# A change to a kernel

A Trainium2 kernel in Tile for eight cores. Each change is traced through the code before it is run; then its result is given, and at the end why.

## The inputs

From the reference program:

~~~python
kernel_name = 'mk_seq_postln_d1_jaxref_r8_d5901f'
_drawn_inputs = setup_float32
def setup_float32(seed: int=0):
    np.random.seed(seed)
    _w = jnp.asarray
    def _L0_attn_setup():
        import jax, jax.numpy as jnp
        import numpy as np
        import math
        B, T, C = (2, 256, 256)
        NH, L = (16, 128)
        key = jax.random.key(0)
        ks = jax.random.split(key, 7)
        s = 0.02
        return {'x': jax.random.normal(ks[0], (B, T, C), dtype=jnp.float32), 'W_lat': jax.random.normal(ks[1], (C, L), dtype=jnp.float32) * s, 'b_lat': jnp.zeros((L,), dtype=jnp.float32), 'W_d': jax.random.normal(ks[2], (C, NH * L), dtype=jnp.float32) * s, 'b_d': jnp.zeros((NH * L,), dtype=jnp.float32), 'W_proj': jax.random.normal(ks[3], (NH * L, C), dtype=jnp.float32) * s, 'b_proj': jnp.zeros((C,), dtype=jnp.float32)}
    _L0_attn_in = _L0_attn_setup()
    def _L0_ffn_setup():
        import jax, jax.numpy as jnp
        import numpy as np
        B, S, D, DFF = (4, 512, 256, 1024)
        CAPACITY_FACTOR = 0.5
        K = int(CAPACITY_FACTOR * S)
        key = jax.random.key(0)
        ks = jax.random.split(key, 5)
        hidden_states = jax.random.normal(ks[0], (B, S, D), dtype=jnp.float32)
        router_weight = jax.random.normal(ks[1], (D,), dtype=jnp.float32) * 0.02
        router_bias = jnp.zeros((1,), dtype=jnp.float32)
        w1 = jax.random.normal(ks[2], (D, DFF), dtype=jnp.float32) * (1.0 / np.sqrt(D))
        b1 = jnp.zeros((DFF,), dtype=jnp.float32)
        w2 = jax.random.normal(ks[3], (DFF, D), dtype=jnp.float32) * (1.0 / np.sqrt(DFF))
        b2 = jnp.zeros((D,), dtype=jnp.float32)
        return {'hidden_states': hidden_states, 'router_weight': router_weight, 'router_bias': router_bias, 'w1': w1, 'b1': b1, 'w2': w2, 'b2': b2}
    _L0_ffn_in = _L0_ffn_setup()
    _d = {'L0_attn_x': _L0_attn_in['x'], 'L0_attn_W_lat': _L0_attn_in['W_lat'], 'L0_attn_b_lat': _L0_attn_in['b_lat'], 'L0_attn_W_d': _L0_attn_in['W_d'], 'L0_attn_b_d': _L0_attn_in['b_d'], 'L0_attn_W_proj': _L0_attn_in['W_proj'], 'L0_attn_b_proj': _L0_attn_in['b_proj'], 'L0_ffn_router_weight': _L0_ffn_in['router_weight'], 'L0_ffn_router_bias': _L0_ffn_in['router_bias'], 'L0_ffn_w1': _L0_ffn_in['w1'], 'L0_ffn_b1': _L0_ffn_in['b1'], 'L0_ffn_w2': _L0_ffn_in['w2'], 'L0_ffn_b2': _L0_ffn_in['b2']}
    _x0 = _d['L0_attn_x']
    _d['L0_attn_x'] = jax.random.normal(jax.random.fold_in(jax.random.key(0), 1), (2, 512, 256), dtype=_x0.dtype)
    del _x0
    return _d
def setup_float32(seed=0):
    import zlib
    import numpy as np
    out = dict(_drawn_inputs(seed))
    spreads = {'L0_attn_b_lat': (0.0, 0.1),
     'L0_attn_b_d': (0.0, 2.0),
     'L0_attn_b_proj': (0.0, 0.1),
     'L0_ffn_b1': (0.0, 0.596),
     'L0_ffn_b2': (0.0, 0.411)}
    factors = {'L0_attn_W_d': 6.639}
    for name, (base, spread) in spreads.items():
        noise = np.random.default_rng([zlib.crc32(name.encode()), seed]).standard_normal(out[name].shape)
        drawn = base * np.exp(spread * noise) if base else spread * noise
        out[name] = jnp.asarray(drawn.astype(out[name].dtype))
    for name, factor in factors.items():
        out[name] = (out[name] * factor).astype(out[name].dtype)
    return out
def setup_inputs():
    return {k: jnp.asarray(v).astype(jnp.bfloat16) for k, v in setup_float32(0).items()}
~~~

## The kernel

This version passes the check below.

~~~python
import math
import ml_dtypes
import numpy as np
import concourse.bass as bass
from concourse import mybir
BF = mybir.dt.bfloat16
F32 = mybir.dt.float32
I32 = mybir.dt.int32
ALU = mybir.AluOpType
ACT = mybir.ActivationFunctionType
SCALE = 1.0 / math.sqrt(128.0)
TINY = float(np.finfo(np.float32).tiny)
EPS = 1e-5
SAFE = 1e15
def input_shard_spec():
    return {"L0_attn_x": ("core_a", None, None)}
def kernel(tc, ins, outs):
    nc = tc.nc
    x, w_lat, b_lat = ins["L0_attn_x"], ins["L0_attn_W_lat"], ins["L0_attn_b_lat"]
    w_d, b_d = ins["L0_attn_W_d"], ins["L0_attn_b_d"]
    w_proj, b_proj = ins["L0_attn_W_proj"], ins["L0_attn_b_proj"]
    rw, rb = ins["L0_ffn_router_weight"], ins["L0_ffn_router_bias"]
    w1, b1, w2, b2 = ins["L0_ffn_w1"], ins["L0_ffn_b1"], ins["L0_ffn_w2"], ins["L0_ffn_b2"]
    out = outs[0]
    groups = [list(range(8))]
    NT = 224 + 32 + 6
    tab = np.zeros((8, 128, NT), np.float32)
    s = np.arange(128)[:, None]
    j = np.arange(32)[None, :]
    for pid in range(8):
        c = pid % 4
        tab[pid, :, 96:128] = s == 4 * j + c
        tab[pid, :, 224:256] = (s - 4 * j) <= c
        tab[pid, :, 256] = c
        tab[pid, :, 257:261] = pid // 4
    tab_d = nc.inline_tensor(tab.astype(ml_dtypes.bfloat16).reshape(8 * 128, NT), name="tab")
    eye_d = nc.inline_tensor(np.eye(128, dtype=np.float32).astype(ml_dtypes.bfloat16), name="eye")
    pid_a = nc.scalar.partition_id()
    with (
        tc.manual_schedule(),
        tc.sbuf_pool(name="const", bufs=1) as cp,
        tc.sbuf_pool(name="work", bufs=1) as wp,
        tc.sbuf_pool(name="ring", bufs=2) as rp,
        tc.psum_pool(name="ps", bufs=1) as pp,
    ):
        def bank(name, shape, dt=F32):
            return pp.tile([128] + shape, dt, name=name)
        x_sb = cp.tile([128, 4, 256], BF, name="x_sb")
        nc.sync.dma_start(out=x_sb[:], in_=x[0].rearrange("(k s) d -> s k d", s=128))
        ident = cp.tile([128, 128], BF, name="ident")
        nc.sync.dma_start(out=ident[:], in_=eye_d[:, :])
        wl = cp.tile([128, 2, 128], BF, name="wl")
        nc.sync.dma_start(out=wl[:], in_=w_lat.rearrange("(k p) l -> p k l", p=128))
        tb = cp.tile([128, NT], BF, name="tb")
        nc.scalar.dma_start(out=tb[:], in_=tab_d[bass.ds(pid_a * 128, 128), :])
        brow = cp.tile([32, 128], BF, name="brow")
        nc.gpsimd.dma_start(out=brow[0:16, :], in_=b_d.rearrange("(h l) -> h l", l=128))
        nc.gpsimd.dma_start(out=brow[16:17, :], in_=b_lat.rearrange("(o l) -> o l", o=1))
        wd = cp.tile([128, 2, 2048], BF, name="wd")
        wd_src = w_d.rearrange("(k p) n -> p k n", p=128)
        nc.sync.dma_start(out=wd[:, :, 0:512], in_=wd_src[:, :, 0:512])
        nc.sync.dma_start(out=wd[:, :, 512:1024], in_=wd_src[:, :, 512:1024])
        nc.sync.dma_start(out=wd[:, :, 1024:2048], in_=wd_src[:, :, 1024:2048])
        wpj = cp.tile([128, 16, 256], BF, name="wpj")
        wp_src = w_proj.rearrange("(h p) n -> p h n", p=128)
        nc.sync.dma_start(out=wpj[:, 0:8, :], in_=wp_src[:, 0:8, :])
        nc.sync.dma_start(out=wpj[:, 8:16, :], in_=wp_src[:, 8:16, :])
        w1s = cp.tile([128, 2, 1024], BF, name="w1s")
        nc.sync.dma_start(out=w1s[:], in_=w1.rearrange("(k p) n -> p k n", p=128))
        w2s = cp.tile([128, 8, 256], BF, name="w2s")
        nc.sync.dma_start(out=w2s[:], in_=w2.rearrange("(k p) n -> p k n", p=128))
        def sel(k):
            return tb[:, 96 - 32 * k : 224 - 32 * k]
        mask = tb[:, 224:256]
        dum = cp.tile([128, 512], BF, name="dum")
        nc.vector.memset(dum[:], 0.0)
        d1 = cp.tile([128, 1], F32, name="d1")
        nc.vector.memset(d1[:], 0.0)
        nc.scalar.activation(d1[:], d1[:], ACT.Exp)
        def spin(n, w=512):
            pw = bank("yt", [512])
            for _ in range(n):
                nc.tensor.matmul(pw[:, 0:w], lhsT=dum[:, 0:128], rhs=dum[:, 0:w], start=True, stop=True)
        spin(24, 128)
        ones = cp.tile([128, 128], BF, name="ones")
        nc.vector.memset(ones[:], 1.0)
        kaug = cp.tile([128, 4, 129], BF, name="kaug")
        nc.vector.memset(kaug[:, :, 128:129], 1.0)
        PT = []
        for i in range(2):
            t = cp.tile([128, 4 * 544], BF, name=f"PT{i}")
            (nc.vector if i == 0 else nc.gpsimd).memset(t[:], 0.0)
            PT.append(t)
        rowb = cp.tile([128, 1536], BF, name="rowb")
        nc.gpsimd.memset(rowb[:], 0.0)
        nc.gpsimd.dma_start(out=rowb[0:1, 0:256], in_=b_proj.rearrange("(o l) -> o l", o=1))
        nc.gpsimd.dma_start(out=rowb[0:1, 256:512], in_=b2.rearrange("(o l) -> o l", o=1))
        nc.gpsimd.dma_start(out=rowb[0:1, 512:1536], in_=b1.rearrange("(o l) -> o l", o=1))
        rwb = cp.tile([128, 256], BF, name="rwb")
        nc.gpsimd.dma_start(out=rwb[:], in_=rw.rearrange("(o d) -> o d", o=1).broadcast_to([128, 256]))
        rwm = cp.tile([128, 1], F32, name="rwm")
        rwc = cp.tile([128, 256], F32, name="rwc")
        rbb = cp.tile([128, 1], BF, name="rbb")
        nc.gpsimd.dma_start(out=rbb[:], in_=rb.rearrange("(o d) -> o d", o=1).broadcast_to([128, 1]))
        eye = cp.tile([128, 128], F32, name="eye")
        nc.gpsimd.tensor_copy(eye[:], ident[:])
        tok = wp.tile([128, 4, 128], I32, name="tok")
        nc.gpsimd.iota(tok[:], [[1, 4], [-4, 128]], base=0, channel_multiplier=4)
        tokf = wp.tile([128, 4, 128], F32, name="tokf")
        nc.gpsimd.tensor_copy(tokf[:], tok[:])
        cf = wp.tile([128, 1], F32, name="cf")
        nc.gpsimd.tensor_copy(cf[:], tb[:, 256:257])
        bm = wp.tile([128, 4, 1], I32, name="bm")
        nc.gpsimd.tensor_copy(bm[:], tb[:, 257:261].unsqueeze(2))
        eps_t = wp.tile([128, 4, 128], F32, name="eps_t")
        nc.gpsimd.tensor_scalar(eps_t[:], tokf[:], cf[:, 0:1], TINY, ALU.is_lt, ALU.mult)
        qtok = wp.tile([128, 512], I32, name="qtok")
        nc.gpsimd.iota(qtok[:], [[1, 512]], base=0, channel_multiplier=-4)
        epsc = cp.tile([128, 2], F32, name="epsc")
        nc.gpsimd.memset(epsc[:, 0:1], EPS)
        nc.gpsimd.memset(epsc[:, 1:2], 0.25 * EPS)
        xT = cp.tile([128, 2, 4, 128], BF, name="xT")
        xqT = cp.tile([128, 2, 128], BF, name="xqT")
        for k in range(2):
            px = bank("sA" if k == 0 else "sB", [4, 128], BF)
            for b in range(4):
                nc.tensor.transpose(px[:, b, :], x_sb[:, b, 128 * k : 128 * (k + 1)], ident[:])
            if k == 0:
                nc.scalar.copy(xT[:, k, :, :], px[:])
                pxq = bank("yA", [2, 128])
                for kk in range(2):
                    for b in range(4):
                        nc.tensor.matmul(
                            pxq[:, kk, 32 * b : 32 * b + 32],
                            lhsT=x_sb[:, b, 128 * kk : 128 * (kk + 1)],
                            rhs=tb[:, 96:128],
                            start=True,
                            stop=True,
                        )
                nc.vector.tensor_copy(xqT[:], pxq[:])
            else:
                nc.vector.tensor_copy(xT[:, k, :, :], px[:])
        pb = bank("yB", [32], BF)
        nc.tensor.transpose(pb[:, 0:17], brow[0:17, :], ident[0:17, 0:17])
        bcol = cp.tile([128, 17], F32, name="bcol")
        nc.vector.tensor_copy(bcol[:], pb[:, 0:17])
        qT = cp.tile([128, 16, 128], BF, name="qT")
        def emit_q(g):
            pq = bank("q", [4, 128])
            for hh in range(4):
                h = 4 * g + hh
                for k in range(2):
                    nc.tensor.matmul(
                        pq[:, hh, :], lhsT=wd[:, k, 128 * h : 128 * (h + 1)], rhs=xqT[:, k, :], start=k == 0, stop=k == 1
                    )
            nc.vector.tensor_tensor(
                qT[:, 4 * g : 4 * g + 4, :],
                pq[:],
                bcol[:, 4 * g : 4 * g + 4].unsqueeze(2).broadcast_to([128, 4, 128]),
                ALU.add,
            )
        emit_q(0)
        kT = cp.tile([128, 4, 128], BF, name="kT")
        pk = bank("sC", [4, 128])
        for k in range(2):
            nc.tensor.matmul(pk[:], lhsT=wl[:, k, :], rhs=xT[:, k, :, :], start=k == 0, stop=k == 1)
        nc.scalar.activation(kT[:], pk[:], ACT.Identity, bias=bcol[:, 16:17])
        def emit_s(g):
            q4 = qT[:, 4 * g : 4 * g + 4, :]
            pt = PT[g % 2]
            sA = bank("sA", [4, 128])
            sB = bank("sB", [4, 96])
            sC = bank("sC", [384])
            sC2 = sC[:, 0:256].rearrange("p (h m) -> p h m", h=4)
            sC3 = sC[:, 256:384].rearrange("p (h m) -> p h m", h=4)
            dst = [sA[:], sB[:], sC2, sC3]
            for k in range(4):
                nc.tensor.matmul(dst[k], lhsT=kT[:, k, :], rhs=q4[:, :, 32 * k : 128], start=True, stop=True)
            for k in range(4):
                o = pt[:, 512 * k : 512 * k + 512].rearrange("p (h m) -> p h m", h=4)[:, :, 32 * k : 128]
                nc.scalar.activation(o, dst[k], ACT.Exp, scale=SCALE)
        def emit_mask(g):
            pt = PT[g % 2]
            dg = (
                pt[:].rearrange("p (k w) -> p k w", w=544)[:, :, 0:512].rearrange("p k (h m) -> p k h m", m=128)[:, :, :, 0:32]
            )
            nc.vector.tensor_tensor(dg, dg, mask.unsqueeze(1).unsqueeze(1).broadcast_to([128, 4, 4, 32]), ALU.mult)
        rd = cp.tile([128, 16, 1], F32, name="rd")
        YN = {}
        YT = {}
        def emit_av(g):
            pt = PT[g % 2]
            for half in range(2):
                h0 = 4 * g + 2 * half
                py = bank("yA" if half == 0 else "yB", [2, 129])
                for hh in range(2):
                    for k in range(4):
                        o = 512 * k + 128 * (2 * half + hh)
                        nc.tensor.matmul(py[:, hh, :], lhsT=pt[:, o : o + 128], rhs=kaug[:, k, :], start=k == 0, stop=k == 3)
                nc.vector.reciprocal(rd[:, h0 : h0 + 2, :], py[:, :, 128:129])
                yn = rp.tile([128, 2, 128], BF, name=f"yn{half}")
                nc.vector.tensor_tensor(yn[:], py[:, :, 0:128], rd[:, h0 : h0 + 2, :].broadcast_to([128, 2, 128]), ALU.mult)
                YN[g, half] = yn
        def emit_tr(g):
            yt = rp.tile([128, 4, 128], BF, name="yt")
            YT[g] = yt
            if g == 3:
                for half in range(2):
                    pyt = bank("yt" if half == 0 else "yB", [2, 128], BF)
                    yn = YN.pop((g, half))
                    for hh in range(2):
                        nc.tensor.transpose(pyt[:, hh, :], yn[:, hh, :], ident[:])
                    (nc.scalar.copy if half == 0 else nc.vector.tensor_copy)(yt[:, 2 * half : 2 * half + 2, :], pyt[:])
                return
            pyt = bank("yt", [4, 128], BF)
            for half in range(2):
                yn = YN.pop((g, half))
                for hh in range(2):
                    nc.tensor.transpose(pyt[:, 2 * half + hh, :], yn[:, hh, :], ident[:])
            nc.scalar.copy(yt[:], pyt[:])
        emit_s(0)
        pka = bank("yB", [4, 128], BF)
        for b in range(4):
            nc.tensor.transpose(pka[:, b, :], kT[:, b, :], ident[:])
        nc.vector.tensor_copy(kaug[:, :, 0:128], pka[:])
        emit_q(1)
        po = bank("acc", [256])
        for b in range(4):
            nc.tensor.matmul(po[:], lhsT=sel(b), rhs=x_sb[:, b, :], start=b == 0, stop=False)
        def emit_proj(g):
            yt = YT.pop(g)
            for hh in range(4):
                nc.tensor.matmul(po[:], lhsT=yt[:, hh, :], rhs=wpj[:, 4 * g + hh, :], start=False, stop=g == 3 and hh == 3)
        emit_mask(0)
        for g in range(4):
            if g == 3:
                nc.vector.scalar_tensor_tensor(rwc[:], rwb[:], 1.0 / 256.0, rwb[:], ALU.mult, ALU.bypass, accum_out=rwm[:])
                nc.vector.tensor_scalar(rwc[:], rwb[:], rwm[:, 0:1], None, ALU.subtract)
            if g < 3:
                emit_s(g + 1)
            if g < 2:
                emit_q(g + 2)
            if g > 0:
                emit_tr(g - 1)
            if g < 3:
                emit_mask(g + 1)
            emit_av(g)
            if g > 0:
                emit_proj(g - 1)
        nc.scalar.activation(d1[:], epsc[:, 0:1], ACT.Sqrt)
        emit_tr(3)
        ok1 = wp.tile([128, 16, 1], F32, name="ok1")
        nc.vector.tensor_scalar(ok1[:], rd[:], SAFE, None, ALU.is_gt)
        ok2 = wp.tile([128, 16, 1], F32, name="ok2")
        okc = wp.tile([128, 1], F32, name="okc")
        nc.vector.scalar_tensor_tensor(ok2[:], rd[:], SAFE, ok1[:], ALU.is_lt, ALU.mult, accum_out=okc[:])
        okb = wp.tile([128, 1], BF, name="okb")
        nc.vector.tensor_copy(okb[:], okc[:])
        pok = bank("sC", [1])
        nc.tensor.matmul(pok[:], lhsT=ones[:], rhs=okb[:], start=True, stop=True)
        oki = wp.tile([128, 1], I32, name="oki")
        nc.vector.tensor_copy(oki[:], pok[:])
        nc.tensor.matmul(po[:], lhsT=ones[:], rhs=rowb[:, 0:256], start=False, stop=False)
        emit_proj(3)
        fs = bank("sA", [512])
        ft = bank("sB", [4, 128], BF)
        fy = bank("sC", [128])
        n_ok = nc.values_load(
            oki[0:1, 0:1],
            min_val=0,
            max_val=2048,
            skip_runtime_bounds_check_because="a count of 128 x 16 flags",
        )
        with tc.If(n_ok < 2048):
            fm = wp.tile([128, 4, 128], F32, name="fm")
            nc.vector.memset(fm[:], 0.0)
            fe = wp.tile([128, 512], F32, name="fe")
            fp = wp.tile([128, 512], BF, name="fp")
            fpt = wp.tile([128, 4, 128], BF, name="fpt")
            fyt = wp.tile([128, 128], BF, name="fyt")
            fx = wp.tile([128, 4], F32, name="fx")
            nc.vector.tensor_scalar(fe[:], qtok[:], cf[:, 0:1], -1e38, ALU.is_gt, ALU.mult)
            for b in range(4):
                nc.tensor.matmul(po[:], lhsT=sel(b), rhs=x_sb[:, b, :], start=b == 0, stop=False)
            nc.tensor.matmul(po[:], lhsT=ones[:], rhs=rowb[:, 0:256], start=False, stop=True)
            fmf = fm[:].rearrange("p k s -> p (k s)")
            with tc.For_i(0, 16, hint_engines=()) as h:
                q1 = qT[:, bass.ds(h, 1), :].rearrange("p o m -> p (o m)")
                w1h = wpj[:, bass.ds(h, 1), :].rearrange("p o n -> p (o n)")
                nc.tensor.matmul(fs[:], lhsT=q1, rhs=kT[:].rearrange("p k s -> p (k s)"), start=True, stop=True)
                nc.vector.tensor_tensor(fmf, fs[:], fe[:], ALU.add)
                nc.vector.reduce_max(fx[:, 0:1], fmf, axis=mybir.AxisListType.X)
                nc.vector.tensor_scalar(fx[:, 1:2], fx[:, 0:1], -SCALE, None, ALU.mult)
                nc.scalar.activation(fp[:], fmf, ACT.Exp, bias=fx[:, 1:2], scale=SCALE, accum_out=fx[:, 2:3])
                nc.vector.reciprocal(fx[:, 3:4], fx[:, 2:3])
                nc.vector.tensor_scalar(fp[:], fp[:], fx[:, 3:4], None, ALU.mult)
                for b in range(4):
                    nc.tensor.transpose(ft[:, b, :], fp[:, 128 * b : 128 * (b + 1)], ident[:])
                nc.vector.tensor_copy(fpt[:], ft[:])
                for b in range(4):
                    nc.tensor.matmul(fy[:], lhsT=kaug[:, b, 0:128], rhs=fpt[:, b, :], start=b == 0, stop=b == 3)
                nc.vector.tensor_copy(fyt[:], fy[:])
                nc.tensor.matmul(po[:], lhsT=fyt[:], rhs=w1h, start=False, stop=True, skip_group_check=True)
            nc.scalar.activation(d1[:], epsc[:, 0:1], ACT.Sqrt)
        ph = [bank(n, [2, 128]) for n in ("sA", "sB", "sC", "q")]
        for f in range(8):
            nc.tensor.matmul(
                ph[f // 2][:, f % 2, :], lhsT=rowb[:, 512 + 128 * f : 640 + 128 * f], rhs=ones[:], start=f % 2 == 0, stop=False,
                skip_group_check=True,
            )
        pf = bank("yA", [256])
        nc.tensor.matmul(pf[:], lhsT=ones[:], rhs=rowb[:, 256:512], start=True, stop=False)
        spin(3)
        def rstd(var, i, name, between=None):
            v = wp.tile([128, 1], F32, name=name + "_v")
            nc.scalar.activation(v[:], var, ACT.Sqrt, bias=epsc[:, i : i + 1])
            if between:
                between()
            r = wp.tile([128, 1], F32, name=name + "_r")
            nc.vector.reciprocal(r[:], v[:])
            return r
        st = wp.tile([128, 6], F32, name="st")
        nc.vector.bn_stats(st[:], po[:])
        mv = wp.tile([128, 2], F32, name="mv")
        nc.vector.bn_aggr(mv[:], st[:])
        junk = wp.tile([128, 256], F32, name="junk")
        dot = wp.tile([128, 1], F32, name="dot")
        def emit_dot():
            nc.vector.scalar_tensor_tensor(junk[:], po[:], 1.0, rwc[:], ALU.mult, ALU.mult, accum_out=dot[:])
        rs = rstd(mv[:, 1:2], 0, "r1", emit_dot)
        nc.scalar.activation(d1[:], rs[:], ACT.Gelu_apprx_tanh)
        sc = wp.tile([128, 1], F32, name="sc")
        nc.vector.tensor_tensor(sc[:], dot[:], rs[:], ALU.mult)
        allsc = wp.tile([128, 8, 1], F32, name="allsc")
        with tc.collective(replica_groups=groups, shared_outs=[allsc[:]], sems=1) as cc:
            inc = cc.remote_dma_broadcast_einops(allsc[:], sc[:], remote_sem=cc.sems[0], repeat="R p f -> S p R f")
            cc.wait_inc(cc.sems[0], inc, acquire=[allsc[:]])
        x1b = wp.tile([128, 256], BF, name="x1b")
        x1T = wp.tile([128, 2, 128], BF, name="x1T")
        px = bank("yt", [2, 128], BF)
        for k in range(2):
            d = slice(128 * k, 128 * (k + 1))
            nc.vector.tensor_scalar(x1b[:, d], po[:, d], mv[:, 0:1], rs[:, 0:1], ALU.subtract, ALU.mult)
        for k in range(2):
            nc.tensor.transpose(px[:, k, :], x1b[:, 128 * k : 128 * (k + 1)], ident[:])
        nc.vector.tensor_copy(x1T[:], px[:])
        scw = wp.tile([128, 128], F32, name="scw")
        nc.scalar.activation(scw[:], dum[:, 0:128], ACT.Identity, bias=sc[:, 0:1])
        x1 = wp.tile([128, 256], F32, name="x1")
        nc.vector.tensor_scalar(x1[:], po[:], mv[:, 0:1], rs[:, 0:1], ALU.subtract, ALU.mult)
        z = wp.tile([128, 1], F32, name="z")
        nc.vector.tensor_scalar(z[:], sc[:], rbb[:, 0:1], 0.5, ALU.add, ALU.mult)
        h1 = wp.tile([128, 8, 128], BF, name="h1")
        for i in range(4):
            for f in range(2 * i, 2 * i + 2):
                for k in range(2):
                    nc.tensor.matmul(
                        ph[i][:, f % 2, :], lhsT=w1s[:, k, 128 * f : 128 * (f + 1)], rhs=x1T[:, k, :], start=False,
                        stop=k == 1 and f % 2 == 1, skip_group_check=True,
                    )
            nc.scalar.activation(h1[:, 2 * i : 2 * i + 2, :], ph[i][:], ACT.Gelu_apprx_tanh)
            if i == 1:
                pr = bank("yB", [128])
                nc.tensor.transpose(pr[:], scw[:], eye[:])
                srow = wp.tile([128, 128], F32, name="srow")
                nc.vector.tensor_copy(srow[:], pr[:])
        th = wp.tile([128, 1], F32, name="th")
        nc.scalar.activation(th[:], z[:], ACT.Tanh)
        nc.scalar.activation(d1[:], th[:], ACT.Square)
        nc.scalar.activation(d1[:], d1[:], ACT.Sqrt)
        for f in range(8):
            nc.tensor.matmul(pf[:], lhsT=h1[:, f, :], rhs=w2s[:, f, :], start=False, stop=f == 7)
        bsc = wp.tile([128, 4, 1], F32, name="bsc")
        nc.vector.tensor_copy(bsc[:], allsc[:, 0:4, :])
        nc.vector.copy_predicated(bsc[:], bm[:], allsc[:, 4:8, :])
        gt = wp.tile([128, 4, 128], BF, name="gt")
        for r in range(4):
            nc.vector.scalar_tensor_tensor(gt[:, r, :], srow[:], bsc[:, r, :], eps_t[:, r, :], ALU.subtract, ALU.is_lt)
        pc = bank("yt", [1])
        for r in range(4):
            nc.tensor.matmul(pc[:], lhsT=gt[:, r, :], rhs=ones[:, 0:1], start=r == 0, stop=r == 3)
        sg = wp.tile([128, 1], F32, name="sg")
        nc.vector.tensor_scalar(sg[:], th[:], 0.25, 0.25, ALU.mult, ALU.add)
        gate = wp.tile([128, 1], F32, name="gate")
        nc.vector.tensor_scalar(gate[:], pc[:], 256.0, sg[:, 0:1], ALU.is_lt, ALU.mult)
        x2 = wp.tile([128, 256], F32, name="x2")
        nc.vector.scalar_tensor_tensor(x2[:], pf[:], gate[:, 0:1], x1[:], ALU.mult, ALU.add)
        st2 = wp.tile([128, 6], F32, name="st2")
        nc.vector.bn_stats(st2[:], x2[:])
        mv2 = wp.tile([128, 2], F32, name="mv2")
        nc.vector.bn_aggr(mv2[:], st2[:])
        rs2 = rstd(mv2[:, 1:2], 1, "r2")
        mine = wp.tile([128, 256], BF, name="mine")
        nc.vector.tensor_scalar(mine[:], x2[:], mv2[:, 0:1], rs2[:, 0:1], ALU.subtract, ALU.mult)
        every = wp.tile([128, 8, 256], BF, name="every")
        with tc.collective(replica_groups=groups, shared_outs=[every[:]], sems=1) as cc:
            inc = cc.remote_dma_broadcast_einops(every[:], mine[:], remote_sem=cc.sems[0], repeat="R p f -> S p R f")
            cc.wait_inc(cc.sems[0], inc, acquire=[every[:]])
        for b in range(2):
            eng = nc.sync if b == 0 else nc.scalar
            eng.dma_start(
                out=out[b].rearrange("(p c) d -> p (c d)", c=4), in_=every[:, 4 * b : 4 * b + 4, :].rearrange("p c d -> p (c d)")
            )
~~~

## The check

Each version is built for the chip and then run in the instruction-level simulator with its race detector on. The run must end, and the outputs must be finite and agree with the reference within bounds. A version can fail by a data race, a semaphore race, a deadlock, NaN or inf, wrong values, a read of memory that it has not written, or a refusal by the build. The simulator fills memory that was never written with NaN and refuses most reads of bytes that still belong to an earlier tile. Tile gives a tile its slot at its first write; tiles of one tag take their slots in the order in which the code first writes them, while other ready work may be reordered; a deadlock over slots is found when the kernel is built.

## Change 1, to the kernel above

~~~diff
--- before.py
+++ after.py
@@ -11,6 +11,7 @@
 SCALE = 1.0 / math.sqrt(128.0)
 TINY = float(np.finfo(np.float32).tiny)
 EPS = 1e-5
+ALL_OK = 0x45000000
 SAFE = 1e15
 def input_shard_spec():
     return {"L0_attn_x": ("core_a", None, None)}
@@ -164,7 +165,8 @@
         pk = bank("sC", [4, 128])
         for k in range(2):
             nc.tensor.matmul(pk[:], lhsT=wl[:, k, :], rhs=xT[:, k, :, :], start=k == 0, stop=k == 1)
-        nc.scalar.activation(kT[:], pk[:], ACT.Identity, bias=bcol[:, 16:17])
+        for b in range(0, 4, 2):
+            nc.scalar.activation(kT[:, b : b + 2, :], pk[:, b : b + 2, :], ACT.Identity, bias=bcol[:, 16:17])
         def emit_s(g):
             q4 = qT[:, 4 * g : 4 * g + 4, :]
             pt = PT[g % 2]
@@ -249,29 +251,27 @@
                 emit_proj(g - 1)
         nc.scalar.activation(d1[:], epsc[:, 0:1], ACT.Sqrt)
         emit_tr(3)
-        ok1 = wp.tile([128, 16, 1], F32, name="ok1")
-        nc.vector.tensor_scalar(ok1[:], rd[:], SAFE, None, ALU.is_gt)
-        ok2 = wp.tile([128, 16, 1], F32, name="ok2")
-        okc = wp.tile([128, 1], F32, name="okc")
-        nc.vector.scalar_tensor_tensor(ok2[:], rd[:], SAFE, ok1[:], ALU.is_lt, ALU.mult, accum_out=okc[:])
-        okb = wp.tile([128, 1], BF, name="okb")
-        nc.vector.tensor_copy(okb[:], okc[:])
-        pok = bank("sC", [1])
-        nc.tensor.matmul(pok[:], lhsT=ones[:], rhs=okb[:], start=True, stop=True)
-        oki = wp.tile([128, 1], I32, name="oki")
-        nc.vector.tensor_copy(oki[:], pok[:])
+        okt = wp.tile([128, 16, 1], F32, name="okt")
+        nc.gpsimd.tensor_scalar(okt[:], rd[:], SAFE, 1.0 / SAFE, ALU.min, ALU.max)
+        oke = wp.tile([128, 16, 1], BF, name="oke")
+        nc.gpsimd.tensor_tensor(oke[:], okt[:], rd[:], ALU.is_equal)
+        pok = bank("sC", [16])
+        nc.tensor.matmul(pok[:], lhsT=ones[:], rhs=oke[:].rearrange("p h o -> p (h o)"), start=True, stop=True)
+        okj = wp.tile([128, 16], F32, name="okj")
+        okn = wp.tile([128, 1], F32, name="okn")
+        nc.scalar.activation(okj[:], pok[:], ACT.Identity, accum_out=okn[:])
         nc.tensor.matmul(po[:], lhsT=ones[:], rhs=rowb[:, 0:256], start=False, stop=False)
         emit_proj(3)
         fs = bank("sA", [512])
         ft = bank("sB", [4, 128], BF)
         fy = bank("sC", [128])
         n_ok = nc.values_load(
-            oki[0:1, 0:1],
+            okn[0:1, 0:1].bitcast(I32),
             min_val=0,
-            max_val=2048,
+            max_val=ALL_OK,
             skip_runtime_bounds_check_because="a count of 128 x 16 flags",
         )
-        with tc.If(n_ok < 2048):
+        with tc.If(n_ok < ALL_OK):
             fm = wp.tile([128, 4, 128], F32, name="fm")
             nc.vector.memset(fm[:], 0.0)
             fe = wp.tile([128, 512], F32, name="fe")
@@ -332,24 +332,24 @@
         sc = wp.tile([128, 1], F32, name="sc")
         nc.vector.tensor_tensor(sc[:], dot[:], rs[:], ALU.mult)
         allsc = wp.tile([128, 8, 1], F32, name="allsc")
+        scw = wp.tile([128, 128], F32, name="scw")
+        z = wp.tile([128, 1], F32, name="z")
         with tc.collective(replica_groups=groups, shared_outs=[allsc[:]], sems=1) as cc:
             inc = cc.remote_dma_broadcast_einops(allsc[:], sc[:], remote_sem=cc.sems[0], repeat="R p f -> S p R f")
+            nc.gpsimd.tensor_copy(scw[:], sc[:].broadcast_to([128, 128]))
+            nc.gpsimd.tensor_scalar(z[:], sc[:], rbb[:, 0:1], 0.5, ALU.add, ALU.mult)
             cc.wait_inc(cc.sems[0], inc, acquire=[allsc[:]])
         x1b = wp.tile([128, 256], BF, name="x1b")
         x1T = wp.tile([128, 2, 128], BF, name="x1T")
         px = bank("yt", [2, 128], BF)
-        for k in range(2):
-            d = slice(128 * k, 128 * (k + 1))
-            nc.vector.tensor_scalar(x1b[:, d], po[:, d], mv[:, 0:1], rs[:, 0:1], ALU.subtract, ALU.mult)
+        nc.vector.tensor_scalar(x1b[:], po[:], mv[:, 0:1], rs[:, 0:1], ALU.subtract, ALU.mult)
         for k in range(2):
             nc.tensor.transpose(px[:, k, :], x1b[:, 128 * k : 128 * (k + 1)], ident[:])
         nc.vector.tensor_copy(x1T[:], px[:])
-        scw = wp.tile([128, 128], F32, name="scw")
-        nc.scalar.activation(scw[:], dum[:, 0:128], ACT.Identity, bias=sc[:, 0:1])
-        x1 = wp.tile([128, 256], F32, name="x1")
-        nc.vector.tensor_scalar(x1[:], po[:], mv[:, 0:1], rs[:, 0:1], ALU.subtract, ALU.mult)
-        z = wp.tile([128, 1], F32, name="z")
-        nc.vector.tensor_scalar(z[:], sc[:], rbb[:, 0:1], 0.5, ALU.add, ALU.mult)
+        pr = bank("yB", [128])
+        nc.tensor.transpose(pr[:], scw[:], eye[:])
+        srow = wp.tile([128, 128], F32, name="srow")
+        nc.scalar.copy(srow[:], pr[:])
         h1 = wp.tile([128, 8, 128], BF, name="h1")
         for i in range(4):
             for f in range(2 * i, 2 * i + 2):
@@ -359,11 +359,6 @@
                         stop=k == 1 and f % 2 == 1, skip_group_check=True,
                     )
             nc.scalar.activation(h1[:, 2 * i : 2 * i + 2, :], ph[i][:], ACT.Gelu_apprx_tanh)
-            if i == 1:
-                pr = bank("yB", [128])
-                nc.tensor.transpose(pr[:], scw[:], eye[:])
-                srow = wp.tile([128, 128], F32, name="srow")
-                nc.vector.tensor_copy(srow[:], pr[:])
         th = wp.tile([128, 1], F32, name="th")
         nc.scalar.activation(th[:], z[:], ACT.Tanh)
         nc.scalar.activation(d1[:], th[:], ACT.Square)
@@ -376,6 +371,8 @@
         gt = wp.tile([128, 4, 128], BF, name="gt")
         for r in range(4):
             nc.vector.scalar_tensor_tensor(gt[:, r, :], srow[:], bsc[:, r, :], eps_t[:, r, :], ALU.subtract, ALU.is_lt)
+        x1 = wp.tile([128, 256], F32, name="x1")
+        nc.vector.tensor_scalar(x1[:], po[:], mv[:, 0:1], rs[:, 0:1], ALU.subtract, ALU.mult)
         pc = bank("yt", [1])
         for r in range(4):
             nc.tensor.matmul(pc[:], lhsT=gt[:, r, :], rhs=ones[:, 0:1], start=r == 0, stop=r == 3)
~~~

### Trace

1. The hunks in order.
 - `ALL_OK = 0x45000000` is a new constant.
 - The bias activation into `kT` becomes two, over blocks 0:2 and 2:4 of bank sC.
 - The flag code becomes two GpSimd ops (`okt`, `oke`), a 16-column matmul into `pok` (bank sC), and a ScalarE sum into `okn`. `values_load` reads `okn` bitcast, and the test is `n_ok < ALL_OK`.
 - `scw` and `z` are written by GpSimd between the broadcast and `wait_inc`.
 - The two `x1b` halves merge into one op.
 - `pr` (bank yB) and `srow` move ahead of the `h1` loop, with `srow` now written by ScalarE.
 - `x1` moves after the `gt` loop.

2. `kT` split. `for b in range(0, 4, 2)` gives b=0 and b=2. The outputs are `kT[:, 0:2, :]` and `kT[:, 2:4, :]`, both read from `pk` with bias `bcol[:, 16:17]`. All 512 columns are written. Both reads follow the k=1 matmul into `pk`, and the next sC writer (`emit_s(0)`) is a new tile of that tag, which waits for both. Closed.

3. What did the old test count? `ok1` is `rd > 1e15`, and `ok2` is `(rd < 1e15) * ok1`. No value satisfies both, so `okc` was 0 everywhere, `n_ok` was 0, and the `If` body always ran and rewrote `po` from `start=b == 0`. The new test clamps `rd` to [1e-15, 1e15] and counts values left equal.

4. Does the new count reach the constant? Each `oke` element is 1.0 when in range, and a NaN fails `is_equal`. The `ones` matmul gives 128.0 in each of 16 columns, and the accumulator gives 2048.0 = 2^11. The exponent field is 127+11=138=0x8A, so the bits are 0x45000000. Positive floats order like their bit patterns: 2047.0 is 0x44FFE000, which is smaller. With every flag set, `n_ok < ALL_OK` is false and the body is skipped. The bits lie below 2^31 and equal `max_val`.

5. So the result now comes from the fast path; is that path right? `dg` with stride 544 addresses 544k+128h+m for m in 0:32, which is 512k+128h+32k+m, the diagonal block of chunk k.
 - k=0: exp fills m 0:128, mask on 0:32.
 - k=2: exp fills 64:128, mask on 64:96, and 0:64 stays at the memset zero.
 - k=3: exp fills 96:128, all of it masked.
 Row m=32b+j is token 128b+4j+c by `tb[:, 96:128]`, and the mask `(s - 4j) <= c` is causal for it. The fallback's `qtok > c`, where `qtok` holds t - 4p, says the same.

6. The fast sum. `kaug` column 128 is 1.0, so `py[:, :, 128:129]` is the denominator; `rd` is its reciprocal, and `yn` is normalized. `yt` holds [l, m], and `wpj[:, 4*g+hh, :]` is head 4g+hh. `po` starts with `sel(0)` and then receives residual blocks 1 to 3, heads 0 to 11, the `rowb[:, 0:256]` bias, and heads 12 to 15, the last with `stop=True`. Only one `start=True` is issued in bank acc, so no bits are cleared midway, as the Trainium skill (PSUM page) requires of an accumulation group.

7. Are the exponentials in range? q has spread about 2.1 from weights (16·0.02·6.639) and 2.0 from bias, near 2.9. k is near 0.33. The dot over 128 is near 11, and after SCALE about 1. Sums run from about 1 to some thousands, so `rd` is far inside [1e-15, 1e15] and no inf arises. These instructions also ran before the change, with only their product discarded.

8. Flag engines. `okt` and `oke` are GpSimd ops on SBUF only. `rd` is complete once `emit_av(3)` has written elements 12 to 15. `oke` reads `okt` on the same engine, and Tile supplies that semaphore; each core also reads only its own partitions. `pok` is read by ScalarE, which may read PSUM. `okn` is written by that activation before `values_load`; it is F32, so the sum is not low precision.

9. Skipped body and banks. `fs`, `ft`, `fy` are first written inside the body; `ph` later takes sA, sB, sC with its own start matmuls. With the body skipped, the `pok` reader is `okj`, already complete before the load of `okn`. `bn_stats(st, po)` reads the finished group from step 6.

10. GpSimd ops inside the collective. `nc.gpsimd.tensor_copy(scw[:], sc[:].broadcast_to([128, 128]))` and the `z` op read `sc`, `rbb` and write whole tiles `scw` (128 fp32) and `z`. `sc` is produced before the block, and the broadcast only reads it. Neither op touches `allsc`, so the remote writes cannot collide with them. Could they hold up another core? They read nothing that arrives remotely, and the broadcast is issued ahead of them. Readers (`pr` transpose, `th`) come after the block, so Tile orders them.

11. Is `rbb[:, 0:1]`, bf16, a legal scalar for GpSimd? The Vector engine page allows a [P,1] operand at its own dtype; for GpSimd the Trainium skill does not say. The kernel casts `cf` to F32 before its GpSimd use, which makes this the least certain operand. No printed line forbids it, so it remains a risk rather than a finding.

12. `pr` and `srow`. Bank yB was last used by `pyt` in `emit_tr(3)`, read by `tensor_copy`; the new `pr` waits for that. The transpose is fp32 with the fp32 `eye`, as before, and `scw[p, j]=sc[p]`, so row i of `pr` lists all scores. `nc.scalar.copy` reads PSUM legally. `srow` is written before `gt` reads it. Both `srow` and `allsc` carry the same fp32 scores, so ranking is unchanged.

13. `x1b` and `x1`. One op over 256 columns replaces two identical halves, and the transposes follow. `x1` still reads `po`, `mv`, `rs`, none rewritten after the collective; bank acc has no later writer. `x2` reads `x1` after its write. Closed.

14. Weighing: no race, hang or unwritten read emerged. The largest behavioural change is that the fast path now supplies `po`, closed by steps 5 to 7. The riskiest new access is the GpSimd pair inside the collective, closed for ordering by `sc` being finished before the block and both outputs being read only after it. The bf16 scalar leaves some doubt of a build refusal. The forecast is a pass.

Verdict before the run: it passes the check (chance of passing: 75 in 100).

### Result

The version was refused by the build.

~~~text
AssertionError: tensor_tensor on nc.gpsimd: is_equal with in0 dt.float32, in1 dt.float32 and out dt.bfloat16 has no Pool-engine datapath: with a floating-point out the Pool engine runs only pow, or add, subtract and mult on floating-point inputs (neuron-cc: NCC_IBIR766 "the Pool engine only supports pow/add/subtract/mult for float TensorTensor", or NCC_IXCG966 / NCC_IXCG083 when in0 is a 32- or 64-bit integer); use nc.vector.tensor_tensor
~~~

## Trying a fix

The build refuses a `tensor_tensor` on `nc.gpsimd` with `is_equal`, two float32 inputs and a bfloat16 output. The only such line is `nc.gpsimd.tensor_tensor(oke[:], okt[:], rd[:], ALU.is_equal)`: `okt` and `rd` are F32, `oke` is BF. The message lists pow for a floating-point output, or add, subtract and mult on floating-point inputs, so the comparison has no Pool datapath. The change set this off by adding that line; the removed flag code ran on VectorE. Step 8 looked at memory and ordering, not at the operation. One repair is to supply the 1.0 or 0.0 flag from an engine that has the comparison. `nc.vector`, which the message names, gives the same `oke`, so clamp, matmul and `ALL_OK` stay. No other `nc.gpsimd.tensor_tensor` is printed.

~~~diff
--- before.py
+++ after.py
@@ -255,5 +255,5 @@
         nc.gpsimd.tensor_scalar(okt[:], rd[:], SAFE, 1.0 / SAFE, ALU.min, ALU.max)
         oke = wp.tile([128, 16, 1], BF, name="oke")
-        nc.gpsimd.tensor_tensor(oke[:], okt[:], rd[:], ALU.is_equal)
+        nc.vector.tensor_tensor(oke[:], okt[:], rd[:], ALU.is_equal)
         pok = bank("sC", [16])
         nc.tensor.matmul(pok[:], lhsT=ones[:], rhs=oke[:].rearrange("p h o -> p (h o)"), start=True, stop=True)
~~~

VectorE compares the two F32 tiles and writes exact bf16 flags. Tile orders the read of `okt` after the GpSimd clamp, and the `pok` matmul after `oke`; no tile or bank is added. The refusal may have hidden a later one: the bf16 scalar `rbb` of the GpSimd `z` line, the ops within the collective, or the large `max_val`. The skipped body also brings the fast path's values into use for the first time. The pass remains likelier. Chance of passing: 77 in 100.

The patched version passed the check.

The run confirms that the build accepts the compare on VectorE and that the rest of the change passes with it, bf16 `rbb` on GpSimd included; the patched version was not run on a chip. The patch cures the fault. It gives up the change's move of that one compare to GpSimd. The pass does not show that the `If` body was skipped, since both paths may give outputs within bounds.

## Why change 1 failed

The rule that decides the case comes from the message: on GpSimd the operator of a `tensor_tensor` has to be checked together with the dtype of its output, and a compare into a floating-point tile has no datapath there. Before the change both flag comparisons, `ok1` and `ok2`, were VectorE instructions, and neither was a `tensor_tensor`. The GpSimd comparison that did build, in `eps_t`, is a `tensor_scalar`, to which this rule does not apply.

On a chip. The build refuses this version, so no program exists and nothing reaches a chip.

The trace in hindsight. The forecast before the first run was wrong. Step 8 failed: it passed the pair with "`okt` and `oke` are GpSimd ops on SBUF only", testing memory and ordering but assuming that any ALU operator is available to a GpSimd `tensor_tensor`. In the first kernel GpSimd runs `memset`, `tensor_copy`, `iota`, DMA starts and one `tensor_scalar`, and no `tensor_tensor`, so no passing line vouched for the compare.

Step 11 spent the operand doubt on the wrong instruction: the `z` line with bf16 `rbb[:, 0:1]` stands in the patched version, which passed.

Step 10's pair of GpSimd ops inside the collective stands there too. Step 3's account of the old count, and the constants in step 4, recount correctly, and the patched version keeps `ALL_OK` as it was.

To carry over. When a change moves a comparison to GpSimd as a two-tensor `tensor_tensor`, check the operator together with the output dtype: with a floating-point output only pow, or add, subtract and mult on floating-point inputs, build, while a `tensor_scalar` compare against a per-partition scalar was accepted here.
